# A change to a kernel

A Trainium2 kernel in Tile for eight cores. Each change is traced through the code before it is run; then its result is given, and at the end why.

## The inputs

From the reference program:

~~~python
kernel_name = 'mk_seq_postln_d1_jaxref_r4_790da4'
~~~

The reference program's inputs, by name, type and shape, before any split over the cores:

~~~text
L0_attn_x: bfloat16 [2, 2048, 256]
L0_attn_norm_w: bfloat16 [256]
L0_attn_norm_b: bfloat16 [256]
L0_attn_in_proj_w: bfloat16 [1024, 256]
L0_attn_conv_w: bfloat16 [512, 1, 4]
L0_attn_conv_b: bfloat16 [512]
L0_attn_x_proj_w: bfloat16 [33, 512]
L0_attn_dt_w: bfloat16 [512, 1]
L0_attn_dt_b: bfloat16 [512]
L0_attn_A_log: bfloat16 [512, 16]
L0_attn_D_skip: bfloat16 [512]
L0_attn_out_proj_w: bfloat16 [256, 512]
L0_ffn_router_w: bfloat16 [256, 8]
L0_ffn_router_b: bfloat16 [8]
L0_ffn_w1: bfloat16 [8, 256, 1024]
L0_ffn_b1: bfloat16 [8, 1024]
L0_ffn_w2: bfloat16 [8, 1024, 256]
L0_ffn_b2: bfloat16 [8, 256]
~~~

## The kernel

This version passes the check below.

~~~python
import numpy as np
import ml_dtypes
from concourse import mybir
import concourse.bass as bass
F = mybir.dt.float32
B = mybir.dt.bfloat16
A = mybir.ActivationFunctionType
O = mybir.AluOpType
ALL = [list(range(8))]
NP = 4
T = 128
CAP = 640
EPS = 1e-5
NE = 8
def input_shard_spec():
    return {}
def _consts():
    ident = np.eye(128, dtype=np.float32)
    tri = np.triu(np.ones((128, 128), np.float32))
    red = np.zeros((128, 256), np.float32)
    for dd in range(8):
        red[dd * 16:dd * 16 + 16, 120 + dd] = 1
    ones = np.ones((128, 128), np.float32)
    c = np.concatenate([ident, 2 * ident, tri, ones, red], 1)
    return c.astype(ml_dtypes.bfloat16)
def _percore():
    t = np.zeros((8, 128, 160), np.float32)
    for r in range(8):
        t[r, :, 0] = 1.0 if r > 0 else 0.0
        for q in range(r):
            t[r, q, 32:160] = 1.0
    return t.astype(ml_dtypes.bfloat16)
def kernel(tc, ins, outs):
    nc = tc.nc
    v, s, g, pe = nc.vector, nc.scalar, nc.gpsimd, nc.tensor
    I = {k[3:] if k.startswith("L0_") else k: a[tuple(slice(None) for _ in a.shape)] for k, a in ins.items()}
    pid = nc.sync.partition_id()
    cdram = nc.inline_tensor(_consts(), name="ctab")
    pdram = nc.inline_tensor(_percore(), name="ptab")
    from contextlib import ExitStack
    with ExitStack() as st:
        cp = st.enter_context(tc.sbuf_pool(name="const", bufs=1))
        wk = st.enter_context(tc.sbuf_pool(name="work", bufs=2))
        sc = st.enter_context(tc.sbuf_pool(name="scan", bufs=3))
        pc3 = st.enter_context(tc.sbuf_pool(name="piece", bufs=4))
        tp = st.enter_context(tc.sbuf_pool(name="tmp", bufs=1))
        ps_gen = st.enter_context(tc.psum_pool(name="psg", bufs=4))
        ps_y = st.enter_context(tc.psum_pool(name="psy", bufs=1))
        ps_o = st.enter_context(tc.psum_pool(name="pso", bufs=2))
        ps_a = st.enter_context(tc.psum_pool(name="psa", bufs=1))
        with tc.manual_schedule(engines={mybir.EngineType.Activation, mybir.EngineType.DVE, mybir.EngineType.Pool, mybir.EngineType.PE}):
            _body(tc, nc, I, outs, pid, cdram, pdram, cp, wk, sc, pc3, tp, ps_gen, ps_y, ps_o, ps_a)
def _body(tc, nc, I, outs, pid, cdram, pdram, cp, wk, sc, pc3, tp, ps_gen, ps_y, ps_o, ps_a):
    v, s, g, pe = nc.vector, nc.scalar, nc.gpsimd, nc.tensor
    def setE():
        s.preload_act_table_set("natural_log_exp_and_others")
    def setS():
        s.preload_act_table_set("silu_and_others")
    def setG():
        s.preload_act_table_set("gelu_and_others")
    setE()
    xf = I["attn_x"].flatten_outer_dims()
    xv = xf.rearrange("(p r t) d -> p r t d", p=NP, r=8)
    ct = cp.tile([128, 4 * 128 + 256], B, name="ct")
    ident, ident2, tri, ones = (ct[:, k * 128:(k + 1) * 128] for k in range(4))
    red = ct[:, 512:768]
    x_sb = cp.tile([128, NP, 256], B, name="x_sb")
    xh_sb = [cp.tile([6, 256], B, name=f"xh{j}") for j in range(2)]
    vb = cp.tile([128, 16], B, name="vb")
    cw_b = cp.tile([128, 4, 4], B, name="cw_b")
    pad = cp.tile([128, 1024], B, name="pad")
    al_b = cp.tile([128, 4, 2], B, name="al_b")
    pt = cp.tile([128, 160], B, name="pt")
    rw = cp.tile([128, 2, NE], B, name="rw")
    rb = cp.tile([128, NE], B, name="rb")
    b2 = cp.tile([NE, 256], B, name="b2")
    eps = cp.tile([128, 1], F, name="eps")
    mhalf = cp.tile([128, 1], F, name="mhalf")
    one64 = cp.tile([128, 1], F, name="one64")
    mv = cp.tile([128, NP + 2, 2], F, name="mv")
    rs = cp.tile([128, NP + 2], F, name="rs")
    xwT = cp.tile([128, 4, 128], B, name="xwT")
    wi_n = wk.tile([128, 8, 256], B, name="wi_n", tag="oa", bufs=1)
    xw_n = wk.tile([33, 512], B, name="xw_n", tag="k1", bufs=18)
    wo_n = [wk.tile([128, 4, 128], B, name="wo_n", tag="k1", bufs=18) for _ in range(2)]
    w1 = cp.tile([128, NE, 2, 1024], B, name="w1")
    pre_w = cp.tile([128, 4096], B, name="pre_w", tag="w2_3")
    wiT = pre_w[:, :2048].rearrange("p (k c) -> p k c", k=2)
    diag = pre_w[:, 2048:].rearrange("p (a c) -> p a c", a=16)
    w2 = []
    pmask = pt[:, 0:1]
    ltsel = pt[:8, 32:160]
    v.memset(xwT[:], 0.0)
    v.memset(eps[:], EPS)
    v.memset(mhalf[:], -0.5)
    v.memset(mv[:], 1.0)
    v.memset(one64[:], 0.0)
    v.memset(one64[64:65, :], 1.0)
    v.memset(rb[:], 0.0)
    v.memset(pad[:], 0.0)
    zero = cp.tile([128, 256], B, name="zero")
    v.memset(zero[:], 0.0)
    warm = ps_o.tile([128, 256], F, name="po")
    def warm_up(n, cols):
        for _ in range(n):
            pe.matmul(warm[:, :cols], zero[:, :128], zero[:, :cols], start=True, stop=True)
    warm_up(22, 256)
    wiv = I["attn_in_proj_w"].rearrange("(a p) d -> p a d", p=128)
    nc.scalar.dma_start(ct[:, :128], cdram[:, :128])
    def halo_load(p):
        dst = xh_sb[p // 2][3 * (p % 2):3 * (p % 2) + 3, :]
        if p == 0:
            prev = (pid + 7) % 8
            nc.sync.dma_start(dst, xv[0, bass.ds(prev, 1), 125:128, :].rearrange("o t d -> (o t) d"))
        else:
            nc.sync.dma_start(dst, xf[bass.ds(pid * 128 + (p * 1024 - 3), 3), :])
    nc.sync.dma_start(x_sb[:, 0, :], xv[0, bass.ds(pid, 1), :, :].rearrange("o t d -> t (o d)"))
    halo_load(0)
    halo_load(1)
    nc.sync.dma_start(wi_n[:, :4], wiv[:, :4])
    nc.sync.dma_start(wi_n[:, 4:], wiv[:, 4:])
    nc.sync.dma_start(x_sb[:, 1, :], xv[1, bass.ds(pid, 1), :, :].rearrange("o t d -> t (o d)"))
    nc.sync.dma_start(pt[:], pdram[bass.ds(pid, 1), :, :].rearrange("o p c -> p (o c)"))
    g.dma_start(vb[:, 0:2], I["attn_norm_w"].rearrange("(k p) -> p k", p=128))
    g.dma_start(vb[:, 2:4], I["attn_norm_b"].rearrange("(k p) -> p k", p=128))
    g.dma_start(cw_b[:], I["attn_conv_w"].rearrange("(a p) o k -> p a (o k)", p=128))
    g.dma_start(xw_n[:], I["attn_x_proj_w"])
    g.dma_start(ct[:, 128:], cdram[:, 128:])
    nc.scalar.dma_start(pad[0:1, :512], I["attn_dt_w"].rearrange("c o -> o c"))
    nc.scalar.dma_start(pad[64:65, :512], I["attn_dt_b"].rearrange("(o c) -> o c", o=1))
    nc.scalar.dma_start(pad[0:1, 512:], I["attn_conv_b"].rearrange("(o c) -> o c", o=1))
    nc.scalar.dma_start(vb[:, 4:8], I["attn_D_skip"].rearrange("(k p) -> p k", p=128))
    def load_weights(c, eng):
        e, w = 2 * (c % 4), c // 4
        if w == 0:
            eng.dma_start(w1[:, e:e + 2].rearrange("p e k h -> p (e k) h"),
                          I["ffn_w1"][e:e + 2].rearrange("e (k p) h -> p (e k) h", p=128))
        else:
            t = cp.tile([128, 16, 256], B, name=f"w2_{e // 2}")
            w2.append(t)
            eng.dma_start(t[:], I["ffn_w2"][e:e + 2].rearrange("e (q p) d -> p (e q) d", p=128))
    R = {}
    def fold_load(c, eng):
        if c == 1:
            R[2 * c], R[2 * c + 1] = (sc.tile([128, 1024], B, name="da", bufs=8)[:] for _ in range(2))
        else:
            t = wk.tile([128, 2, 1024], B, name=f"r{c}", tag="oa" if c == 2 else "r3", bufs=1)
            R[2 * c], R[2 * c + 1] = t[:, 0, :], t[:, 1, :]
        if c == 1:
            for e in (2 * c, 2 * c + 1):
                eng.dma_start(R[e], I["ffn_w1"][e, 0:1, :].broadcast_to([128, 1024]))
        else:
            eng.dma_start(t[:], I["ffn_w1"][2 * c:2 * c + 2, 0, :].rearrange("(o e) h -> o e h", o=1).broadcast_to([128, 2, 1024]))
        if c != 1:
            load_weights(c, eng)
    def fold(e, eng=v):
        eng.tensor_tensor(w1[:, e], w1[:, e], R.pop(e)[:, None, :].broadcast_to([128, 2, 1024]), O.subtract)
    def fold_bias(c):
        g.dma_start(w1[0:1, 4 * c:4 * c + 4, 0, :], I["ffn_b1"][4 * c:4 * c + 4, :].rearrange("(o e) h -> o e h", o=1))
    def tr_ps(shape):
        return ps_gen.tile(shape, B, name="g")
    def layer_stats(dst, src, P):
        st6 = wk.tile([P, 6], F, name="st6")
        v.bn_stats(st6[:], src)
        v.bn_aggr(dst, st6[:])
    def rstd(c0, c1):
        s.activation(rs[:, c0:c1], mv[:, c0:c1, 1], A.Ln, bias=eps[:])
        s.activation(rs[:, c0:c1], rs[:, c0:c1], A.Exp, scale=-0.5)
    MC = {0: 0, 1: 2, 2: 3, 3: 4}
    HCOL = (1, 5)
    layer_stats(mv[:, 0, :], x_sb[:, 0, :], 128)
    rstd(0, 1)
    vf = cp.tile([128, 4], F, name="vf")
    xnh = cp.tile([6, 256], B, name="xnh")
    hT = cp.tile([128, 2, NP * 3], B, name="hT")
    nw, nb = vf[:, 0:2], vf[:, 2:4]
    def halo(j):
        v.tensor_scalar(xnh[:], xh_sb[j][:], mv[:6, HCOL[j], 0:1], rs[:6, HCOL[j]:HCOL[j] + 1], O.subtract, O.mult)
        ph = tr_ps([128, 2, 16])
        for k in range(2):
            pe.transpose(ph[:, k, :6], xnh[:, k * 128:(k + 1) * 128], ident[:6, :6])
        yield
        for k in range(2):
            v.tensor_scalar(hT[:, k, 6 * j:6 * j + 6], ph[:, k, :6], nw[:, k:k + 1], nb[:, k:k + 1], O.mult, O.add)
        v.tensor_tensor(hT[:, :, 6 * j:6 * j + 3], hT[:, :, 6 * j:6 * j + 3], pmask[:, :, None].broadcast_to([128, 2, 3]), O.mult)
        yield
    PIECE = [dict() for _ in range(NP)]
    def preA(p):
        d = PIECE[p]
        xn = wk.tile([128, 256], B, name="xn")
        v.tensor_scalar(xn[:], x_sb[:, p, :], mv[:, MC[p], 0:1], rs[:, MC[p]:MC[p] + 1], O.subtract, O.mult)
        pw = tr_ps([128, 2, 128])
        for k in range(2):
            pe.transpose(pw[:, k, :], xn[:, k * 128:(k + 1) * 128], ident)
        if p == 0:
            yield
        xT = wk.tile([128, 2, 131], B, name="xT")
        for k in range(2):
            if p == 1:
                v.tensor_scalar(xT[:, k, 3:131], pw[:, k, :], nw[:, k:k + 1], nb[:, k:k + 1], O.mult, O.add)
            else:
                s.activation(xT[:, k, 3:131], pw[:, k, :], A.Identity, bias=nb[:, k:k + 1], scale=nw[:, k:k + 1])
        if p == 1:
            v.tensor_copy(xT[:, :, 0:3], hT[:, :, 3:6])
        yield
        if p != 1:
            v.tensor_copy(xT[:, :, 0:3], hT[:, :, 3 * p:3 * p + 3])
        xi = wk.tile([128, 4, 131], B, name="xi")
        halves = []
        for a2 in range(2):
            pi = ps_gen.tile([128, 2, 131], F, name="g")
            halves.append(pi)
            for b in range(2):
                a = 2 * a2 + b
                for k in range(2):
                    pe.matmul(pi[:, b], wiT[:, k, a * 128:(a + 1) * 128], xT[:, k], start=(b == 0 and k == 0), stop=(b == 1 and k == 1))
        if p == 0:
            yield
        for a2 in range(2):
            s.activation(xi[:, 2 * a2:2 * a2 + 2], halves[a2][:], A.Copy)
        yield
        def conv():
            d["pcv"] = pcv = ps_gen.tile([128, 4, 128], F, name="g")
            for a in range(4):
                for k in range(4):
                    pe.matmul(pcv[:, a], diag[:, 4 * a + k, :], xi[:, a, k:k + 128], start=(a == 0 and k == 0), stop=False)
                pe.matmul(pcv[:, a], pad[:, 512 + a * 128:512 + (a + 1) * 128], ones, start=False, stop=a == 3)
        def gate():
            d["pz"] = pz = ps_gen.tile([128, 4, 128], F, name="g")
            for a in range(4):
                for k in range(2):
                    pe.matmul(pz[:, a], wiT[:, k, 512 + a * 128:512 + (a + 1) * 128], xT[:, k, 3:131], start=(a == 0 and k == 0), stop=(a == 3 and k == 1))
        def silu_conv():
            d["xc"] = wk.tile([128, 4, 128], B, name="xc", tag="k1", bufs=18)
            s.activation(d["xc"][:], d["pcv"][:], A.Silu)
        def silu_gate():
            d["sz"] = pc3.tile([128, 4, 128], B, name="sz")
            s.activation(d["sz"][:], d["pz"][:], A.Silu)
        def project():
            d["px0"] = px0 = ps_gen.tile([128, 128], F, name="g")
            for a in range(4):
                pe.matmul(px0[:], xwT[:, a, :], d["xc"][:, a], start=a == 0, stop=a == 3)
            d["pb"] = pb = ps_gen.tile([128, 2, 128], F, name="g")
            for w in range(2):
                for a in range(4):
                    pe.matmul(pb[:, w], wx[:, a, w, :], d["xc"][:, a], start=(w == 0 and a == 0), stop=(w == 1 and a == 3))
        def evacuate():
            d["xr"] = wk.tile([128, 128], B, name="xr", bufs=4)
            s.activation(d["xr"][:], d["px0"][:], A.Identity, bias=one64[:])
            d["bc"] = wk.tile([128, 2, 128], B, name="bc", bufs=4)
            s.activation(d["bc"][:], d["pb"][:], A.Copy)
        early = (conv, silu_conv, project, evacuate, gate, silu_gate)
        late = (conv, gate, silu_conv, silu_gate, project, evacuate)
        for step in early if p == 0 else late:
            step()
            yield
    def preB(p):
        d = PIECE[p]
        pv = ps_gen.tile([128, 4, 128], F, name="g")
        for a in range(4):
            pe.matmul(pv[:, a], pad[:, a * 128:(a + 1) * 128], d["xr"][:], start=a == 0, stop=a == 3)
        ex = wk.tile([128, 4, 128], F, name="ex", bufs=2)
        s.activation(ex[:], pv[:], A.Abs)
        s.activation(ex[:], ex[:], A.Exp, scale=-1.0)
        s.activation(ex[:], ex[:], A.Ln, bias=1.0)
        yield
        d["dl"] = dl = wk.tile([128, 4, 128], B, name="dl", tag="k1", bufs=18)
        v.scalar_tensor_tensor(dl[:], pv[:], 0.0, ex[:], O.max, O.add)
        d["dxs"] = dxs = wk.tile([128, 4, 128], B, name="dxs", tag="k1", bufs=18)
        v.tensor_tensor(dxs[:], dl[:], d["xc"][:], O.mult)
        yield
    def skip_term(p, eng=v):
        d = PIECE[p]
        d["xcD"] = pc3.tile([128, 4, 128], B, name="xcD")
        eng.tensor_tensor(d["xcD"][:], d["xc"][:], vb[:, 4:8, None].broadcast_to([128, 4, 128]), O.mult)
    def to_channels(ps):
        shared = []
        for p in ps:
            d = PIECE[p]
            d["bca"] = pc3.tile([128, 8, 2, 128], B, name="bca")
            d["dla"] = pc3.tile([64, 8, 128], B, name="dla")
            d["dxa"] = pc3.tile([64, 8, 128], B, name="dxa")
            shared += [d["bca"][:], d["dla"][:], d["dxa"][:]]
        with tc.collective(replica_groups=ALL, shared_outs=shared, sems=3 * len(ps)) as cc:
            yield
            pat = dict(rearrange="R (S j) a f -> S (a j) R f", sizes={"S": 8, "j": 16})
            got = []
            for n, p in enumerate(ps):
                d = PIECE[p]
                q = cc.sems[3 * n:3 * n + 3]
                i0 = cc.remote_dma_broadcast_einops(d["bca"][:].rearrange("p r q t -> p r (q t)"), d["bc"][:].rearrange("p q t -> p (q t)"),
                                                    remote_sem=q[0], repeat="R p f -> S p R f")
                i1 = cc.remote_dma_broadcast_einops(d["dla"][:], d["dl"][:], remote_sem=q[1], **pat)
                i2 = cc.remote_dma_broadcast_einops(d["dxa"][:], d["dxs"][:], remote_sem=q[2], **pat)
                got += [(q[0], i0, d["bca"]), (q[1], i1, d["dla"]), (q[2], i2, d["dxa"])]
            for sem, inc, t in got:
                cc.wait_inc(sem, inc, acquire=[t[:]])
        yield
    wx = cp.tile([128, 4, 2, 128], B, name="wx")
    An = cp.tile([128, 8], F, name="An")
    woT = cp.tile([128, 4, 256], B, name="woT")
    def prep_in(hh):
        for k in range(2):
            pw = tr_ps([128, 4, 128])
            for a in range(4):
                pe.transpose(pw[:, a, :], wi_n[:, hh * 4 + a, k * 128:(k + 1) * 128], ident)
            if k == 0 or hh == 1:
                v.tensor_scalar(wiT[:, k, hh * 512:(hh + 1) * 512], pw[:].rearrange("p a c -> p (a c)"), 1.0, None, O.mult)
            else:
                s.activation(wiT[:, k, hh * 512:(hh + 1) * 512], pw[:].rearrange("p a c -> p (a c)"), A.Copy)
    def prep_x():
        px = tr_ps([128, 4, 64])
        for a in range(4):
            pe.transpose(px[:, a, :33], xw_n[:, a * 128:(a + 1) * 128], ident[:33, :33])
        v.tensor_copy(xwT[:, :, :33], px[:, :, :33])
        for q in range(2):
            for a in range(4):
                g.tensor_copy(wx[:, a, q, :].rearrange("p (d n) -> p d n", d=8),
                              xwT[:, a, None, 1 + 16 * q:17 + 16 * q].broadcast_to([128, 8, 16]))
    def prep_A():
        s.activation(An[:], al_b[:].rearrange("p a b -> p (a b)"), A.Exp)
        v.tensor_scalar(An[:], An[:], -1.0, None, O.mult)
    def prep_out():
        for b in range(2):
            pw = tr_ps([128, 4, 128])
            for a in range(4):
                pe.transpose(pw[:, a, :], wo_n[b][:, a, :], ident)
            s.activation(woT[:, :, b * 128:(b + 1) * 128], pw[:], A.Copy)
    DA, DX, HL = {}, {}, {}
    def decay(t):
        p, i = divmod(t, 8)
        DA[t] = da = sc.tile([128, 1024], B, name="da", bufs=8)
        nc.sync.dma_start(da[:], PIECE[p]["dla"][8 * i:8 * i + 8].rearrange("p r t -> p (r t)")[:, None].broadcast_to([8, 16, 1024]))
        s.activation(da[:], da[:], A.Exp, scale=An[:, i:i + 1])
    def load_dx(t):
        p, i = divmod(t, 8)
        DX[t] = dx = sc.tile([128, 8, 128], B, name="dx", bufs=6)
        nc.sync.dma_start(dx[:].rearrange("p r t -> p (r t)"),
                          PIECE[p]["dxa"][8 * i:8 * i + 8].rearrange("p r t -> p (r t)")[:, None].broadcast_to([8, 16, 1024]))
    def on_pool(t):
        return t in (3, 4, 5, 6) or (t >= 12)
    def drive(t):
        p, i = divmod(t, 8)
        eng = g if on_pool(t) else v
        eng.tensor_tensor(DX[t][:], DX[t][:], PIECE[p]["bca"][:, :, 0, :], O.mult)
    def scan(t):
        p, i = divmod(t, 8)
        h_ = sc.tile([128, 1024], B, name="h", bufs=2)
        v.tensor_tensor_scan(h_[:], DA.pop(t)[:], DX.pop(t)[:].rearrange("p r t -> p (r t)"), 0.0 if p % 2 == 0 else HL[t - 8][0][:], O.mult, O.add)
        HL[t] = [None, h_]
    def keep(t):
        p, i = divmod(t, 8)
        if p % 2 == 0:
            HL[t][0] = cp.tile([128, 1], F, name=f"hl{p}_{i}")
            v.tensor_copy(HL[t][0][:], HL[t][1][:, 1023:1024])
    HC = {}
    def pool_weighs(t):
        return t >= 8 and t % 8 in (2, 5)
    def weigh(t):
        HC[t] = hc = sc.tile([128, 8, 128], B, name="hc", bufs=4)
        (g if pool_weighs(t) else v).tensor_tensor(hc[:], HL[t][1][:].rearrange("p (r t) -> p r t", r=8), PIECE[t // 8]["bca"][:, :, 1, :], O.mult)
    def reduce(t):
        p, i = divmod(t, 8)
        d = PIECE[p]
        if i == 0:
            d["py"] = ps_y.tile([128, 8, 64], F, name="py")
        hc = HC.pop(t)
        for h in range(2):
            pe.matmul(d["py"][:], red[:, 120 - 8 * i - 64 * h:248 - 8 * i - 64 * h], hc[:, :, 64 * h:64 * h + 64], start=(i == 0 and h == 0), stop=(i == 7 and h == 1))
    cnts = []
    def post(p):
        d = PIECE[p]
        ysb = wk.tile([128, 8, 64], B, name="ysb", bufs=1)
        v.tensor_copy(ysb[:], d["py"][:])
        ya = wk.tile([128, 8, 64], B, name="ya", bufs=1)
        with tc.collective(replica_groups=ALL, shared_outs=[ya[:]], sems=1) as cc:
            (r0,) = cc.sems
            inc = cc.remote_dma_broadcast_einops(
                ya[:], ysb[:], remote_sem=r0, rearrange="R (c j) S t -> S (R j) c t", sizes={"j": 16})
            cc.wait_inc(r0, inc, acquire=[ya[:]])
        yield
        gt = wk.tile([128, 4, 128], B, name="gt", bufs=1)
        halves = lambda t: t[:].rearrange("p a (h t) -> p h a t", h=2)
        v.tensor_tensor(halves(gt), ya[:].rearrange("p (h a) t -> p h a t", h=2), halves(d["xcD"]), O.add)
        v.tensor_tensor(gt[:], gt[:], d["sz"][:], O.mult)
        pa = ps_gen.tile([128, 256], F, name="g")
        for a in range(4):
            pe.matmul(pa[:], gt[:, a, :], woT[:, a, :], start=a == 0, stop=False)
        pe.matmul(pa[:], ident2, x_sb[:, p, :], start=False, stop=True)
        yield
        mvp = wk.tile([128, 2], F, name="mvp")
        layer_stats(mvp[:], pa[:], 128)
        r1 = wk.tile([128, 1], F, name="r1")
        s.activation(r1[:], mvp[:, 1:2], A.Ln, bias=eps[:])
        s.activation(r1[:], r1[:], A.Exp, scale=-0.5)
        yield
        x1 = wk.tile([128, 256], B, name="x1")
        v.tensor_scalar(x1[:], pa[:], mvp[:, 0:1], r1[:], O.subtract, O.mult)
        pw = tr_ps([128, 2, 128])
        for k in range(2):
            pe.transpose(pw[:, k, :], x1[:, k * 128:(k + 1) * 128], ident)
        yield
        x1T = wk.tile([128, 2, 128], B, name="x1T")
        v.tensor_copy(x1T[:], pw[:])
        pl_ = ps_gen.tile([128, NE], F, name="g")
        for k in range(2):
            pe.matmul(pl_[:], x1T[:, k, :], rw[:, k, :], start=k == 0, stop=False)
        pe.matmul(pl_[:], ones, rb[:], start=False, stop=True)
        d.update(x1=x1, x1T=x1T)
        yield
        m8 = wk.tile([128, 8], F, name="m8")
        v.max(m8[:], pl_[:])
        mk = wk.tile([128, NE], B, name="mk")
        v.tensor_scalar(mk[:], pl_[:], m8[:, 1:2], None, O.is_ge)
        nm = wk.tile([128, 1], F, name="nm")
        v.tensor_scalar(nm[:], m8[:, 0:1], -1.0, None, O.mult)
        v.memset(x1T[0:1, 0, :], 1.0)
        sm = wk.tile([128, 1], F, name="sm")
        ge = wk.tile([128, NE], F, name="ge")
        if p < 3:
            s.activation(ge[:], pl_[:], A.Exp, bias=nm[:], accum_out=sm[:])
        else:
            lg = wk.tile([128, NE], F, name="lg")
            v.tensor_copy(lg[:], pl_[:])
        pcn = ps_gen.tile([1, NE], F, name="g")
        pe.matmul(pcn[:], ones[:, 0:1], mk[:], start=True, stop=True)
        yield
        cn = wk.tile([1, NE], B, name="cn")
        v.tensor_copy(cn[:], pcn[:])
        ca = cp.tile([8, NE], B, name=f"ca{p}")
        with tc.collective(replica_groups=ALL, shared_outs=[ca[:]], sems=1) as cc:
            (r0,) = cc.sems
            inc = cc.remote_dma_broadcast_einops(ca[:], cn[:], remote_sem=r0, repeat="R o e -> S (R o) e")
            cc.wait_inc(r0, inc, acquire=[ca[:]])
        cnts.append(ca)
        yield
        pp = ps_gen.tile([128, NE], F, name="g")
        pe.matmul(pp[:], tri, mk[:], start=True, stop=False)
        pe.matmul(pp[:], ltsel, ca[:], start=False, stop=p == 0)
        for q in range(p):
            pe.matmul(pp[:], ones[:8, :], cnts[q][:], start=False, stop=q == p - 1)
        yield
        ok = wk.tile([128, NE], F, name="ok")
        v.scalar_tensor_tensor(ok[:], pp[:], CAP + 0.5, mk[:], O.is_lt, O.mult)
        yield
        if p == 3:
            s.activation(ge[:], lg[:], A.Exp, bias=nm[:], accum_out=sm[:])
        rc = wk.tile([128, 1], F, name="rc")
        v.reciprocal(rc[:], sm[:])
        w = wk.tile([128, NE], F, name="w")
        v.scalar_tensor_tensor(w[:], ge[:], rc[:], ok[:], O.mult, O.mult)
        wb = wk.tile([128, NE], B, name="wb")
        v.tensor_copy(wb[:], w[:])
        d["w"] = w
        yield
        pt_ = ps_gen.tile([NE, 128], F, name="g")
        pe.matmul(pt_[:], wb[:], ident, start=True, stop=True)
        wT = wk.tile([NE, 128], B, name="wT")
        s.activation(wT[:], pt_[:], A.Copy)
        d["wT"] = wT
    def L1(p, e):
        d = PIECE[p]
        hl = []
        for h in range(2):
            phh = ps_gen.tile([128, 4, 128], F, name="g")
            for q in range(4):
                for k in range(2):
                    c = (h * 4 + q) * 128
                    pe.matmul(phh[:, q, :], w1[:, e, k, c:c + 128], d["x1T"][:, k, :], start=(q == 0 and k == 0), stop=(q == 3 and k == 1))
            hs = wk.tile([128, 4, 128], B, name="hs", tag="k1", bufs=18)
            s.activation(hs[:], phh[:], A.Gelu)
            hl.append(hs)
        d["hs", e] = hl
    def L2(p, e):
        d = PIECE[p]
        po = ps_gen.tile([128, 256], F, name="g") if p == 3 and e >= 2 else ps_o.tile([128, 256], F, name="po")
        hl = d.pop(("hs", e))
        for h in range(2):
            for q in range(4):
                pe.matmul(po[:], hl[h][:, q, :], w2[e // 2][:, (e % 2) * 8 + h * 4 + q, :], start=(h == 0 and q == 0), stop=(h == 1 and q == 3))
        d["po", e] = po
    def acc(p, e):
        d = PIECE[p]
        if e == 0:
            d["acc"] = ps_a.tile([128, 256], F, name="acc")
            pe.matmul(d["acc"][:], ident, d["x1"][:], start=True, stop=False)
        d["yw", e] = yw = wk.tile([128, 256], B, name="yw", bufs=3)
        s.activation(yw[:], d.pop(("po", e))[:], A.Copy, scale=d["w"][:, e:e + 1])
    def sum_up(e):
        d = PIECE[3]
        po = d.pop(("po", e))
        if e == 0:
            d["sum"] = wk.tile([128, 256], F, name="sum", bufs=1)
        v.scalar_tensor_tensor(d["sum"][:], po[:], d["w"][:, e:e + 1], (d["x1"] if e == 0 else d["sum"])[:], O.mult, O.add)
    def bias2():
        d = PIECE[3]
        d["acc"] = ps_a.tile([128, 256], F, name="acc")
        pe.matmul(d["acc"][:], d["wT"][:], b2[:], start=True, stop=True)
        v.tensor_tensor(d["sum"][:], d["sum"][:], d["acc"][:], O.add)
        d["acc"] = d["sum"]
    def add(p, e):
        d = PIECE[p]
        pe.matmul(d["acc"][:], ident, d.pop(("yw", e))[:], start=False, stop=False)
        if e == NE - 1:
            pe.matmul(d["acc"][:], d["wT"][:], b2[:], start=False, stop=True)
    def ln2a(p):
        d = PIECE[p]
        d["mv2"] = mv2 = wk.tile([128, 2], F, name="mv2")
        layer_stats(mv2[:], d["acc"][:], 128)
        d["r2"] = r2 = wk.tile([128, 1], F, name="r2")
        if p == 3:
            s.activation(r2[:], mv2[:, 1:2], A.Ln, bias=eps[:])
            s.activation(r2[:], r2[:], A.Exp, scale=-0.5)
        else:
            ve = wk.tile([128, 1], F, name="ve")
            g.tensor_scalar(ve[:], mv2[:, 1:2], EPS, None, O.add)
            g.tensor_tensor(r2[:], ve[:], mhalf[:], O.pow)
            d["mr"] = mr = wk.tile([128, 1], F, name="mr")
            g.tensor_scalar(mr[:], mv2[:, 0:1], -1.0, r2[:], O.mult, O.mult)
    def ln2b(p):
        d = PIECE[p]
        d["ot"] = ot = wk.tile([128, 256], B, name="ot", bufs=4)
        if p == 3:
            v.tensor_scalar(ot[:], d["acc"][:], d["mv2"][:, 0:1], d["r2"][:], O.subtract, O.mult)
        else:
            s.activation(ot[:], d["acc"][:], A.Identity, bias=d["mr"][:], scale=d["r2"][:])
    def ship(p):
        oa = wk.tile([128, 8, 256], B, name="oa", tag="r3" if p % 2 else "oa", bufs=1)
        with tc.collective(replica_groups=ALL, shared_outs=[oa[:]], sems=1) as cc:
            (r0,) = cc.sems
            inc = cc.remote_dma_broadcast_einops(oa[:], PIECE[p]["ot"][:], remote_sem=r0, repeat="R p f -> S p R f")
            cc.wait_inc(r0, inc, acquire=[oa[:]])
        of = outs[0][:, :, :].flatten_outer_dims().rearrange("(p r t) d -> p t r d", p=NP, r=8)
        nc.sync.dma_start(of[p], oa[:])
    nc.sync.dma_start(x_sb[:, 2:, :], xv[2:, bass.ds(pid, 1), :, :].rearrange("p o t d -> t (p o) d"))
    fold_load(0, nc.sync)
    halo_load(2)
    halo_load(3)
    al = I["attn_A_log"].rearrange("(a s b d) n -> s (d n) a b", a=4, s=8, b=2)
    for b in range(2):
        nc.sync.dma_start(al_b[:, :, b], al[bass.ds(pid, 1), :, :, b].rearrange("o p a -> p (o a)"))
    fold_load(1, nc.sync)
    v.tensor_copy(vf[:], vb[:, 0:4])
    A0, A1, A2, A3 = (preA(p) for p in range(NP))
    H0, H1 = halo(0), halo(1)
    X0, X1, X2 = to_channels([0]), to_channels([1]), to_channels([2, 3])
    next(X0)
    g.tensor_tensor(diag, ident[:, None, :].broadcast_to([128, 16, 128]),
                    cw_b[:].rearrange("p a k -> p (a k)")[:, :, None].broadcast_to([128, 16, 128]), O.mult)
    next(A0)
    warm_up(20, 128)
    layer_stats(mv[:6, 1, :], xh_sb[0][:], 6)
    rstd(1, 2)
    next(A0)
    prep_in(0)
    next(H0)
    next(H0)
    warm_up(6, 128)
    next(A0)
    layer_stats(mv[:, 2, :], x_sb[:, 1, :], 128)
    rstd(2, 3)
    next(A0)
    prep_x()
    setS()
    next(A0)
    next(A1)
    prep_in(1)
    next(A0)
    setE()
    PB = [preB(p) for p in range(NP)]
    next(A0)
    skip_term(0)
    for q in (2, 3):
        layer_stats(mv[:, MC[q], :], x_sb[:, q, :], 128)
    layer_stats(mv[:6, 5, :], xh_sb[1][:], 6)
    next(A0)
    next(PB[0])
    next(A1)
    next(PB[0])
    rstd(3, 6)
    prep_A()
    setS()
    next(X0)
    next(A0)
    next(A1)
    next(A1)
    next(A0)
    next(A1)
    next(A1)
    setE()
    fold(0)
    next(A1)
    next(A1)
    fold(1)
    def late_loads():
        for b in range(2):
            g.dma_start(wo_n[b][:], I["attn_out_proj_w"][b * 128:(b + 1) * 128, :].rearrange("p (a c) -> p a c", a=4))
        g.dma_start(rw[:], I["ffn_router_w"].rearrange("(k p) e -> p k e", p=128))
        g.dma_start(rb[0:1, :], I["ffn_router_b"].rearrange("(o e) -> o e", o=1))
        g.dma_start(b2[:], I["ffn_b2"])
    for t in range(3):
        decay(t)
        load_dx(t)
        if t == 1:
            load_weights(1, nc.scalar)
    drive(0)
    sched = {}
    def at(k, fn, *a):
        sched.setdefault(k, []).append((fn, a))
    at(0, fold_load, 2, nc.scalar)
    at(2, fold_load, 3, nc.scalar)
    at(1, late_loads)
    at(0, next, H1)
    at(0, next, A2)
    at(0, decay, 3)
    at(0, load_dx, 3)
    at(0, next, A3)
    at(3, fold, 2)
    at(3, fold, 3)
    at(1, next, H1)
    at(1, next, A2)
    at(1, decay, 4)
    at(1, load_dx, 4)
    at(1, next, A3)
    at(2, decay, 5)
    at(2, load_dx, 5)
    for A_ in (A2, A3):
        at(2, next, A_)
        at(2, next, A_)
    at(3, setS)
    for A_ in (A2, A3):
        at(3, next, A_)
        at(3, next, A_)
    at(3, setE)
    at(4, decay, 6)
    at(4, next, A2)
    at(4, next, A2)
    at(4, next, A3)
    at(4, next, A3)
    at(5, decay, 7)
    at(4, fold, 4, g)
    at(6, skip_term, 1, g)
    at(6, fold, 5, g)
    at(6, next, PB[1])
    at(6, next, PB[2])
    at(6, next, PB[3])
    at(8, next, PB[1])
    at(8, next, X1)
    at(8, next, X1)
    at(9, next, PB[2])
    at(9, next, PB[3])
    at(9, next, X2)
    at(9, next, X2)
    at(9, fold, 6, g)
    at(9, fold, 7, g)
    at(10, skip_term, 2, g)
    at(10, skip_term, 3, g)
    at(4, fold_bias, 0)
    at(11, fold_bias, 1)
    for j, k in enumerate((12, 18, 22, 26)):
        at(k, load_weights, 4 + j, nc.scalar)
    at(12, prep_out)
    for j in range(4):
        at(9, decay, 8 + j)
        at(15, decay, 12 + j)
    for q in range(NP):
        k0 = 16 * (q + 1)
        P = post(q)
        for o in (0, 3, 4, 5, 6, 7, 8, 12, 14, 14, 15):
            if q < 3:
                at(k0 + o, next, P, None)
    for q in range(3):
        k0 = 16 * (q + 1)
        if q < 2:
            for j in range(2):
                at(k0 + 6, decay, 8 * (q + 2) + j)
        at(k0 + 7, setG)
        for e in range(8):
            at(k0 + 7 + e, L1, q, e)
            if q < 2:
                at(k0 + 16 + e, L2, q, e)
                at(k0 + 17 + e, acc, q, e)
                at(k0 + 18 + e, add, q, e)
        at(k0 + 14, setE)
        if q < 2:
            for j, k in zip(range(2, 8), (15, 16, 17, 18, 20, 21)):
                at(k0 + k, decay, 8 * (q + 2) + j)
        if q < 2:
            at(k0 + 27, ln2a, q)
            at(k0 + 30, ln2b, q)
    def finish():
        p3 = lambda: next(P, None)
        p3()
        L2(2, 0)
        L2(2, 1)
        acc(2, 0)
        acc(2, 1)
        p3()
        ship(0)
        L2(2, 2)
        add(2, 0)
        L2(2, 3)
        acc(2, 2)
        add(2, 1)
        p3()
        setG()
        L2(2, 4)
        acc(2, 3)
        add(2, 2)
        p3()
        L2(2, 5)
        acc(2, 4)
        add(2, 3)
        p3()
        ship(1)
        L2(2, 6)
        acc(2, 5)
        add(2, 4)
        p3()
        L1(3, 0)
        L2(2, 7)
        acc(2, 6)
        add(2, 5)
        p3()
        L1(3, 1)
        acc(2, 7)
        add(2, 6)
        L1(3, 2)
        add(2, 7)
        L1(3, 3)
        L1(3, 4)
        p3()
        p3()
        for e in range(5, 8):
            L1(3, e)
        setE()
        L2(3, 0)
        L2(3, 1)
        p3()
        ln2a(2)
        sum_up(0)
        L2(3, 2)
        sum_up(1)
        ln2b(2)
        ship(2)
        L2(3, 3)
        sum_up(2)
        p3()
        for e in range(4, 8):
            L2(3, e)
            sum_up(e - 1)
            if e == 5:
                bias2()
        sum_up(7)
        ln2a(3)
        ln2b(3)
        ship(3)
    def run(k):
        for fn, a in sched.pop(k, ()):
            fn(*a)
    for t in range(32):
        last = t % 8 == 7
        if last:
            weigh(t - 1)
        scan(t)
        if t > 0:
            keep(t - 1)
        if pool_weighs(t):
            weigh(t)
        if last:
            reduce(t - 2)
            reduce(t - 1)
        run(2 * t)
        if last:
            weigh(t)
            reduce(t)
        else:
            if t % 8 >= 2 and not pool_weighs(t - 2):
                reduce(t - 2)
            if t % 8 >= 3 and pool_weighs(t - 3):
                reduce(t - 3)
            if t % 8 != 0 and not pool_weighs(t - 1):
                weigh(t - 1)
        if t + 1 < 32 and not on_pool(t + 1):
            drive(t + 1)
        lead = 3 if t < 8 else 4
        for u in ((12,) if t == 8 else (t + lead,)):
            if u < 32 and on_pool(u):
                drive(u)
        for u in ((8, 9, 10) if t == 4 else (t + 6,)):
            if u < 32 and t not in (2, 3):
                load_dx(u)
        run(2 * t + 1)
    for k in sorted(sched):
        run(k)
    finish()
~~~

## The check

Each version is built for the chip and then run in the instruction-level simulator with its race detector on. The run must end, and the outputs must be finite and agree with the reference within bounds. A version can fail by a data race, a semaphore race, a deadlock, NaN or inf, wrong values, a read of memory that it has not written, or a refusal by the build. The simulator fills memory that was never written with NaN and refuses most reads of bytes that still belong to an earlier tile. Tile gives a tile its slot at its first write; tiles of one tag take their slots in the order in which the code first writes them, while other ready work may be reordered; a deadlock over slots is found when the kernel is built.

## Change 1, to the kernel above

~~~diff
--- before.py
+++ after.py
@@ -194,7 +194,7 @@
             pe.transpose(pw[:, k, :], xn[:, k * 128:(k + 1) * 128], ident)
         if p == 0:
             yield
-        xT = wk.tile([128, 2, 131], B, name="xT")
+        xT = wk.tile([128, 2, 131], B, name="xT", bufs=4)
         for k in range(2):
             if p == 1:
                 v.tensor_scalar(xT[:, k, 3:131], pw[:, k, :], nw[:, k:k + 1], nb[:, k:k + 1], O.mult, O.add)
@@ -249,9 +249,7 @@
             s.activation(d["xr"][:], d["px0"][:], A.Identity, bias=one64[:])
             d["bc"] = wk.tile([128, 2, 128], B, name="bc", bufs=4)
             s.activation(d["bc"][:], d["pb"][:], A.Copy)
-        early = (conv, silu_conv, project, evacuate, gate, silu_gate)
-        late = (conv, gate, silu_conv, silu_gate, project, evacuate)
-        for step in early if p == 0 else late:
+        for step in (conv, silu_conv, project, evacuate, gate, silu_gate):
             step()
             yield
     def preB(p):
@@ -579,18 +577,9 @@
     next(PB[0])
     rstd(3, 6)
     prep_A()
-    setS()
     next(X0)
-    next(A0)
     next(A1)
-    next(A1)
-    next(A0)
-    next(A1)
-    next(A1)
-    setE()
     fold(0)
-    next(A1)
-    next(A1)
     fold(1)
     def late_loads():
         for b in range(2):
@@ -624,19 +613,19 @@
     at(1, next, A3)
     at(2, decay, 5)
     at(2, load_dx, 5)
-    for A_ in (A2, A3):
-        at(2, next, A_)
-        at(2, next, A_)
+    at(2, next, A2)
+    at(2, next, A3)
     at(3, setS)
-    for A_ in (A2, A3):
+    for A_ in (A1, A2, A3):
+        at(3, next, A_)
+        at(3, next, A_)
+    for A_ in (A0, A1, A2, A3):
+        if A_ is not A0:
+            at(3, next, A_)
         at(3, next, A_)
         at(3, next, A_)
     at(3, setE)
     at(4, decay, 6)
-    at(4, next, A2)
-    at(4, next, A2)
-    at(4, next, A3)
-    at(4, next, A3)
     at(5, decay, 7)
     at(4, fold, 4, g)
     at(6, skip_term, 1, g)
@@ -644,15 +633,15 @@
     at(6, next, PB[1])
     at(6, next, PB[2])
     at(6, next, PB[3])
-    at(8, next, PB[1])
-    at(8, next, X1)
-    at(8, next, X1)
-    at(9, next, PB[2])
-    at(9, next, PB[3])
-    at(9, next, X2)
-    at(9, next, X2)
-    at(9, fold, 6, g)
-    at(9, fold, 7, g)
+    at(9, next, PB[1])
+    at(9, next, X1)
+    at(9, next, X1)
+    at(10, next, PB[2])
+    at(10, next, PB[3])
+    at(10, next, X2)
+    at(10, next, X2)
+    at(10, fold, 6, g)
+    at(10, fold, 7, g)
     at(10, skip_term, 2, g)
     at(10, skip_term, 3, g)
     at(4, fold_bias, 0)
@@ -787,8 +776,8 @@
         for u in ((12,) if t == 8 else (t + lead,)):
             if u < 32 and on_pool(u):
                 drive(u)
-        for u in ((8, 9, 10) if t == 4 else (t + 6,)):
-            if u < 32 and t not in (2, 3):
+        for u in ((8, 9, 10, 11) if t == 5 else (t + 6,)):
+            if u < 32 and t not in (2, 3, 4):
                 load_dx(u)
         run(2 * t + 1)
     for k in sorted(sched):
~~~

### Trace

1. Hunks in order.
 - `xT` in `preA` gets `bufs=4`: two more SBUF slots of 2·131·2 = 524 bytes.
 - The `early`/`late` choice goes: every piece runs conv, silu_conv, project, evacuate, gate, silu_gate. Touches `ps_gen` tag `g` (4 slots of one bank).
 - Prologue: two `next(A0)`, four `next(A1)`, then another, with `setS`/`setE` around them, are cut; one `next(A1)` stays after `next(X0)`.
 - Schedule keys 2, 3 and 4: the generator steps are regrouped, all between one `setS` and one `setE` at key 3.
 - PB, X1, X2 and two folds move from 8/9 to 9/10.
 - `load_dx` of 8 to 11 goes to t = 5; t = 4 is skipped. Tag `dx`, 6 slots.

2. `xT` lifetime. Gate now reads `xT[:, k, 3:131]` late, at key 3, for all four pieces. Are four buffers enough? Pieces 0, 1, 2 and 3 allocate one each, four in all, so no slot is reused. The growth of about 1 KiB is small. Closed.

3. Do the generators arrive at the right steps? `preA(0)` yields after the transposes, after xT, after the `pi` matmuls, after the xi copies, then after six steps. The remaining prologue calls on A0 number eight: four for the first part, then conv, silu_conv, project, evacuate. Gate and silu_gate remain, and key 3 has two calls for A0. `preA(1)` yields after xT, after xi, then six steps; three prologue calls reach conv, key 3 gives two (silu_conv, project) and then three (evacuate, gate, silu_gate). A2 and A3: keys 0, 1, 2 give xT, xi, conv, and key 3 the same two plus three. Every step runs once. The `preB` readers of `d["xr"]` and `d["xc"]` at keys 6 and up come after key 3; `preB(0)` runs after A0's evacuate in the prologue. No reader precedes its writer.

4. `dx` slots. Before the loop tiles 0, 1, 2 are loaded, then 3, 4, 5 at keys 0, 1, 2; t = 0 loads 6 and t = 1 loads 7. Key 0 runs before the `load_dx(6)` of t = 0 and key 1 after it, so the order of first writes is 3, 6, 4, 7 (t = 1 precedes key 3, and key 2 precedes it): 0, 1, 2, 3, 6, 4, 5, 7. At t = 5 tiles 8 to 11 take four slots. Scans 0 to 5 have been written by then, leaving 6 and 7 live: 6 slots hold 6, 7 and the four new ones. X1 at key 9 (t = 4) fills `dxa` for piece 1 before t = 5 loads tile 8. `decay(8)` is registered at key 9 after X1, so it also follows. Tile 12 loads at t = 6, after X2 at key 10 only for pieces 2 and 3; tile 12 belongs to piece 1. `drive(12)` is at t = 8. Closed.

5. PSUM tag `g`. `ps_gen` has `bufs=4`, and every `name="g"` tile takes a bank. Which `g` tiles are live on entry to key 3? `conv` of A1 wrote `pcv` in the prologue; conv of A2 and A3 wrote theirs at key 2. Their sole reader is `s.activation(d["xc"][:], d["pcv"][:], A.Silu)` at key 3. So three slots are held and one is left, through which the transposes and `pi` halves of keys 0 and 1 must pass. A2's two `pi` halves are consumed by `s.activation(xi[:, 2 * a2...` one at a time, and at key 1 only pcv1 is held, with three free. That closes for entry.

6. Key 3, first loop, in code order:
 - A1 silu_conv frees pcv1: two free. A1 project writes `px0` and `pb`: none free. Held: pcv2, pcv3, px0_1, pb_1.
 - A2 silu_conv frees pcv2. A2 project: px0_2 takes it. pb_2 needs another slot.
 - Can pb_2 obtain one? The ACT instruction after silu_conv of A2 is silu_conv of A3, which needs only pcv3 already written. ACT proceeds, pcv3 is freed, pb_2 takes it. Held: px0_1, pb_1, px0_2, pb_2.
 - A3 project: px0_3 needs a slot, and all four are held.

7. Who frees one of those four? `px0` is read only by `s.activation(d["xr"][:], d["px0"][:], A.Identity, bias=one64[:])` and `pb` only by the `bc` copy, both in `evacuate`. The second loop is `for A_ in (A0, A1, A2, A3)`, and A0 goes first: `next, next` gives gate and silu_gate of piece 0. Only after that comes A1's evacuate. ACT's code order is therefore silu_conv 1, 2, 3, silu_gate 0, evacuate 1. silu_gate 0 reads `d["pz"]`, a fresh `g` tile that PE's `gate` of piece 0 writes after project of A3.

8. Could anything break the chain? px0_3 waits for evacuate 1; evacuate 1 is behind silu_gate 0 on ACT; silu_gate 0 needs pz_0; pz_0 is behind px0_3, both by PE code order and because tiles of one tag are first written in code order. Only ACT running an evacuate ahead of silu_gate 0 would give px0_3 a slot. The kernel places everything in `tc.manual_schedule(engines={... Activation, DVE, Pool, PE})`, which names both ACT and PE, so their code order is taken as kept. Count check: six tiles (px0, pb of three pieces) must be written before the first evacuate with four slots. The shortage is of two and does not depend on timing.

9. Does the previous arrangement hit the same chain? There, conv and gate of A2 and A3 took exactly four slots, followed by four Silus that free them all, and project came at key 4 with its evacuate directly after. The four-slot constant agrees with that, and the new order exceeds it.

10. Remaining places. Engines and memory of each operand are unchanged, ACT and PE on PSUM. The table sets: evacuate now runs Identity and Copy under the silu set, and the Trainium skill says cheap functions such as copy and identity appear in every set. Moved folds 6 and 7 on Pool at key 10 still precede `L1`, which starts at key 23. No fault there.

11. Forecast: the first and schedule-independent fault is the cycle at key 3 over the four `g` banks, between PE's project of piece 3 and ACT's silu_gate of piece 0. It should be met when the build assigns slots. The residual doubt is whether ACT work might be reordered past silu_gate 0.

Verdict before the run: it deadlocks (chance of passing: 6 in 100).

### Result

The version deadlocked.

~~~text
concourse.bass_interp.DeadlockException: Deadlock detected!
Tile g_645 (needed by I-646, InstMatmult from kernel.py::242) is waiting for a slot of tag 'g' (without tag= or offset=, a tile's tag is its name) of pool 'psg' (bufs=4); all of that tag's slots are held by g_613, g_618, g_629, g_634.
If the tiles on a line above must be live at the same time, raise bufs= for their tag or give some of them another tag.
Core 0, ins I-647, InstMatmult from kernel.py::242 deadlocked waiting for instruction I-646, InstMatmult from kernel.py::242 to start in instruction I-647
Core 0, ins I-648, InstMatmult from kernel.py::242 deadlocked waiting for instruction I-647, InstMatmult from kernel.py::242 to start in instruction I-648
Core 0, ins I-651, InstMatmult from kernel.py::246 deadlocked waiting for instruction I-649, InstMatmult from kernel.py::242 to start in instruction I-651
Core 0, ins I-651, InstMatmult from kernel.py::246 deadlocked waiting for instruction I-646, InstMatmult from kernel.py::242 to start in instruction I-651
Core 0, ins I-652, InstMatmult from kernel.py::246 deadlocked waiting for instruction I-651, InstMatmult from kernel.py::246 to start in instruction I-652
Core 0, ins I-653, InstMatmult from kernel.py::246 deadlocked waiting for instruction I-652, InstMatmult from kernel.py::246 to start in instruction I-653
Core 0, ins I-654, InstMatmult from kernel.py::246 deadlocked waiting for instruction I-653, InstMatmult from kernels/tile_own_6
~~~

## Trying a fix

Steps 6 to 8 found this: g_645, needed by I-646 at line 242, is piece 3's px0; g_613, g_618, g_629 and g_634 are px0 and pb of pieces 1 and 2. A repair must put each evacuate before the next project; the key 3 loops set that order.

~~~diff
--- before.py
+++ after.py
@@ -620,7 +620,6 @@
         at(3, next, A_)
         at(3, next, A_)
+        at(3, next, A_)
     for A_ in (A0, A1, A2, A3):
-        if A_ is not A0:
-            at(3, next, A_)
         at(3, next, A_)
         at(3, next, A_)
~~~

Key 3 starts with three pcv banks held. Silu 1 leaves two free for px0 and pb, and evacuate 1 returns both before project 2; later pieces need fewer. Each gate then takes one bank that its Silu frees. Every generator still gets eight or more steps as before. The hidden risk is space: with four xT slots a count gives about 212,700 of about 212,800 SBUF bytes. The moved key 9 and 10 steps close on recount. Chance of passing: 85 in 100.

The patched version passed the check.

The run confirms that the key 3 order was the fault and that the build fits; it proves no exact SBUF total, and the patched version was not run on a chip. The patch cures the fault, giving up the projects grouped ahead of the evacuates. "A repair must put each evacuate before the next project" is false: evacuating all three pieces before `gate` of A0, in the second loop, would also do.

## Why change 1 failed

The rule is in the code and the message: tiles that an order forces to live together, with those that the freeing instruction itself waits for, cannot outnumber `bufs`. The passing kernel was safe because it wrote no other `g` tile between each `project` and its `evacuate`, so two slots were enough for the pair and came back at once.

On a chip. The build stops while the instructions are being ordered, so no program exists and nothing reaches a chip.

The trace in hindsight. The forecast was right; steps 6 to 8 decided it. Step 5 is false in "one is left, through which the transposes and `pi` halves of keys 0 and 1 must pass": at those keys pcv2 and pcv3 are not yet written, so more than one slot is free. Step 8 is false in "The shortage is of two": besides the six tiles that it counts, silu_gate of piece 0 also needs pz_0, so seven tiles against four, three short. Step 1 is false in two places: of the cut `next(A1)` calls three stand between `setS` and `setE` and two after `fold(0)`, and the `conv` steps of A2 and A3 stay at key 2, outside the pair at key 3. The first result settles the open doubt of step 11: ACT work was not moved past silu_gate 0. The patched version bears out the rest of the change.

To carry over. When generator steps are regrouped across pieces under a manual schedule, take each write that must wait for a slot of a tag. Find the instruction that is to free the slot, and count the tiles of that tag that must be live before it can run. These are the tiles already held, and those that must be written, in the kept order, up to any tile that the instruction itself or an earlier one on its engine still needs. A tile that merely stands ahead of that instruction in the code, and that is not among these, does not count.
